# A change to a kernel

A Trainium2 kernel in raw Bass. Each change is traced through the code before it is run; then its result is given, and at the end why.

## The inputs

From the reference program:

~~~python
kernel_name = 'mk_seq_preln_d2_jaxref_r8_f60ef3'
~~~

The reference program's inputs, by name, type and shape:

~~~text
L0_attn_x: float32 [2, 1024, 128]
L0_attn_Wq: float32 [128, 128]
L0_attn_Wkv: float32 [128, 256]
L0_attn_Wo: float32 [128, 128]
L0_ffn_Wg: float32 [128, 16]
L0_ffn_bg: float32 [16]
L0_ffn_W1: float32 [16, 128, 512]
L0_ffn_b1: float32 [16, 512]
L0_ffn_W2: float32 [16, 512, 128]
L0_ffn_b2: float32 [16, 128]
L1_attn_W_in: float32 [128, 256]
L1_attn_conv_x_w: float32 [128, 1, 4]
L1_attn_conv_x_b: float32 [128]
L1_attn_conv_z_w: float32 [128, 1, 4]
L1_attn_conv_z_b: float32 [128]
L1_attn_W_q: float32 [128, 96]
L1_attn_W_k: float32 [128, 96]
L1_attn_W_v: float32 [128, 192]
L1_attn_W_g: float32 [128, 192]
L1_attn_W_gk: float32 [128, 4]
L1_attn_W_b: float32 [128, 4]
L1_attn_b_b: float32 [4]
L1_attn_A_log: float32 [4]
L1_attn_dt_bias: float32 [4]
L1_attn_g_norm_w: float32 [48]
L1_attn_W_so: float32 [192, 128]
L1_attn_W_out: float32 [256, 128]
L1_ffn_W_r: float32 [128, 128]
L1_ffn_W_k: float32 [128, 128]
L1_ffn_W_v: float32 [128, 128]
L1_ffn_mu_r: float32 [128]
L1_ffn_mu_k: float32 [128]
~~~

## The kernel

This version passes the check below. Parts that the changes do not touch are left out, as marked.

~~~python
from contextlib import ExitStack
import concourse.bass as bass
from concourse import mybir
F32 = mybir.dt.float32
BF16 = mybir.dt.bfloat16
I32 = mybir.dt.int32
U32 = mybir.dt.uint32
ALU = mybir.AluOpType
ACT = mybir.ActivationFunctionType
AX = mybir.AxisListType
P = 128
B, S, D = 2, 1024, 128
NT = B * S
NB = NT // P
BPB = S // P
EPS = 1e-5
H, HD = 16, 8
HG = 4
GR = H // HG
NU = B * GR
SCALE = HD ** -0.5
NPART = 3
Q_TERM = [0, 0, 0, 1, 1, 2]
K_TERM = [0, 1, 2, 0, 1, 0]
NTERM = len(Q_TERM)
KROWS = NTERM * HD
KROWS_M = KROWS + NPART
MASK_VAL = -50000.0
E, FF = 16, 512
CAP = -(-NT // E)
FC = FF // P
WSLOT = 4
CH = 32
NC = S // CH
GH, DK, DV = 4, 24, 48
def score_tiles():
    for a in range(HG // 2):
        for qb in range(BPB):
            n = (qb + 1) * P
            for k0 in range(0, n, 512):
                for j in range(2):
                    yield a, j, qb, k0, min(512, n - k0)
def prob_tiles():
    for c in range(S // 512):
        for kb in range(4 * c + 4):
            q0 = max(kb * P, c * 512)
            yield c, kb, q0, (c + 1) * 512 - q0
STILES = list(score_tiles())
PTILES = list(prob_tiles())
NS = len(STILES)
NPT = len(PTILES)
C0T = 4
S_COLS = sum(x[4] for x in STILES)
LEAD = 3072
SLOTS = [(kind, i) for i in range(NPT) for kind in ("p0", "p1", "v0", "v1")]
def v_halves(i):
    c, kb, q0, w = PTILES[i]
    first = q0 - c * 512
    mid = first if kb == 0 else first + (w // 2 + P - 1) // P * P
    return (first, mid), (mid, 512)
def slot_cost(kind, i):
    if kind[0] == "p":
        return 2 * PTILES[i][3] + (2 * P if PTILES[i][2] == PTILES[i][1] * P else 0)
    lo, hi = v_halves((i - 1) % NPT)[int(kind[1])]
    return 4 * (hi - lo)
def score_schedule():
    ahead, cols = 0, 0
    while cols < LEAD:
        cols += STILES[ahead][4]
        ahead += 1
    total = sum(slot_cost(*x) for x in SLOTS)
    counts, done, cost, cols = [], 0, 0, 0
    for x in SLOTS:
        cost += slot_cost(*x)
        while done < NS and cols + STILES[(ahead + done) % NS][4] / 2 <= S_COLS * cost / total:
            cols += STILES[(ahead + done) % NS][4]
            done += 1
        counts.append(done)
    assert done == NS
    return ahead, counts
AHEAD, SENT = score_schedule()
LAST = NS - AHEAD
TURN = {1: SLOTS.index(("v1", 1)), 0: SLOTS.index(("v1", 5))}
SPREAD = {1: SLOTS.index(("p1", 3)), 0: SLOTS.index(("p1", 7))}
PROJECT = SLOTS.index(("v1", 3))
TMAX = min(s for s in range(len(SLOTS)) if SENT[s] >= LAST) + 3
class Count:
    def __init__(self, eng, sem):
        self.eng, self.sem, self.n = eng, sem, 0
    def fence(self, ins):
        self.n += 1
        ins.then_inc(self.sem, 1)
        self.eng.wait_ge(self.sem, self.n)
def program(nc, t):
    ctx = ExitStack()
    with ctx:
        def sb(name, shape, dt, stack=ctx):
            return stack.enter_context(nc.sbuf_tensor(name, shape, dt))
        def sem(name):
            return ctx.enter_context(nc.semaphore(name))
        ps = ctx.enter_context(nc.psum_tensor("ps", [P, 8, 512], F32))
        def bank(i):
            return ps[:, i, :]
        X = sb("X", [P, NB, D], F32)
        XN = sb("XN", [P, NB, D], F32)
        XT = sb("XT", [P, NT], F32)
        bst = sb("bst", [P, NB, 6], F32)
        mv = sb("mv", [P, NB, 2], F32)
        ve = sb("ve", [P, NB], F32)
        rstd = sb("rstd", [P, NB], F32)
        neghalf = sb("neghalf", [P, 2 * NB * B], F32)
        ident = sb("ident", [P, P], F32)
        identb = sb("identb", [P, P], BF16)
        ones = sb("ones", [P, P], F32)
        x_tok = t["L0_attn_x"].rearrange("b (k p) d -> p (b k) d", p=P)
# ... lines 116 to 126 left out
        def ln_stats(v, q):
            for j in range(4 * q, 4 * q + 4):
                i = nc.vector.bn_stats(bst[:, j, :], X[:, j, :])
            v.fence(i)
            for j in range(4 * q, 4 * q + 4):
                i = nc.vector.bn_aggr(mv[:, j, :], bst[:, j, :])
            v.fence(i)
            nc.vector.tensor_scalar(ve[:, 4 * q:4 * q + 4], mv[:, 4 * q:4 * q + 4, 1], EPS, None,
                                    ALU.add).then_inc(ln_var, 1)
        def ln_power(pool, k, q):
            pool.wait_ge(ln_var, 4 * k + q + 1)
            nc.gpsimd.tensor_tensor(rstd[:, 4 * q:4 * q + 4], ve[:, 4 * q:4 * q + 4],
                                    neghalf[:, 0:4], ALU.pow).then_inc(ln_rstd, 1)
        def ln_apply(dve, k, q):
            dve.wait_ge(ln_rstd, 4 * k + q + 1)
            if k and q == 0:
                dve.wait_ge(ln_tr, 4 * k)
            for j in range(4 * q, 4 * q + 4):
                i = nc.vector.tensor_scalar(XN[:, j, :], X[:, j, :], mv[:, j, 0:1], rstd[:, j:j + 1],
                                            ALU.subtract, ALU.mult)
            i.then_inc(ln_xn, 1)
        def ln_transpose(pe, k, q, b):
            pe.wait_ge(ln_xn, 4 * k + q + 1)
            for j in range(4):
                i = nc.tensor.transpose(bank(b)[:, j * P:(j + 1) * P], XN[:, 4 * q + j, :], ident[:, :])
            i.then_inc(ln_tr, 1)
        def ln_copy(act, k, q, b):
            act.wait_ge(ln_tr, 4 * k + q + 1)
            nc.scalar.activation(XT[:, 512 * q:512 * q + 512], bank(b), ACT.Copy).then_inc(ln_xt, 1)
        W1s = sb("W1s", [P, WSLOT, FF], F32)
        W2s = sb("W2s", [P, WSLOT, FC, D], F32)
# ... lines 158 to 167 left out
        places = nc.dram_tensor("places", [2 * NT, D], F32, kind="Internal").ap()
        answers = nc.dram_tensor("answers", [NT, D], F32, kind="Internal").ap()
# ... lines 170 to 174 left out
        def expert_weights(sp, e):
            if e >= WSLOT:
                sp.wait_ge(b_y, e - WSLOT + 1)
            s = e % WSLOT
            sp.dma_start(W1s[:, s, :], t["L0_ffn_W1"][e]).then_inc(b_w[s], 16)
            sp.dma_start(W2s[:, s, :, :], t["L0_ffn_W2"][e].rearrange("(c p) d -> p c d", p=P)).then_inc(b_w[s], 16)
# ... lines 181 to 195 left out
        Wq = sb("Wq", [P, D], F32, actx)
        Wkv = sb("Wkv", [P, 2 * D], F32, actx)
        WoP = sb("WoP", [P, GR, D], F32, actx)
        selD = sb("selD", [P, HG], F32, actx)
        maskS = sb("maskS", [P, P], BF16, actx)
        maskT = sb("maskT", [P, P], BF16, actx)
        QP = sb("QP", [P, NPART, NT], BF16, actx)
        KP = sb("KP", [P, NPART, NT], BF16, actx)
        rem = sb("rem", [P, 3, 512], F32, actx)
        V = sb("V", [P, NB, D], F32, actx)
        QS = sb("QS", [P, GR, HG // 2, S], BF16, actx)
        KS = sb("KS", [P, 2, GR, HG // 2, S], BF16, actx)
        VX = sb("VX", [P, 2, BPB, HG, 32], F32, actx)
        PR = sb("PR", [P, 2, HG, 512], F32, actx)
        mx0 = sb("mx0", [P, 2, 2, HG // 2, BPB], F32, actx)
        mx1 = sb("mx1", [P, 2, 2, HG // 2, BPB // 2], F32, actx)
        m3 = sb("m3", [P, 2, 2, NPART, HG // 2 * BPB], BF16, actx)
        mr = sb("mr", [P, 2, 2, HG // 2 * BPB], F32, actx)
        MT = sb("MT", [NPART * HG * BPB, 2, P], BF16, actx)
        OT = sb("OT", [P, GR, S], F32, actx)
        RC = sb("RC", [P, 2, 4 * HG], F32, actx)
        Dq = nc.dram_tensor("Dq", [H, NTERM, HD, NT], BF16, kind="Internal").ap()
        Dk = nc.dram_tensor("Dk", [H, NTERM, HD, NT], BF16, kind="Internal").ap()
# ... lines 219 to 223 left out
        a_part = sem("a_part")
        a_vps = sem("a_vps")
        a_v = sem("a_v")
        a_dq = sem("a_dq")
        a_dk = sem("a_dk")
        a_stk = [sem(f"a_stk{i}") for i in range(GR)]
        a_s = sem("a_s")
        a_mx = sem("a_mx")
# ... lines 232 to 242 left out
        a_sp = sem("a_sp")
        a_on = sem("a_on")
        a_y = sem("a_y")
        a_x = sem("a_x")
        SB = (0, 1)
        PVB, MB = 6, 7
        def loads(sp):
            for i in range(4):
                sp.dma_start(X[:, 4 * i:4 * i + 4, :], x_tok[:, 4 * i:4 * i + 4, :]).then_inc(ld_x[i], 16)
            sp.dma_start(Wq[:, :], t["L0_attn_Wq"]).then_inc(ld_w, 16)
            sp.dma_start(Wkv[:, :], t["L0_attn_Wkv"]).then_inc(ld_w, 16)
            sp.wait_ge(a_wz, 1)
            wo = t["L0_attn_Wo"].rearrange("(g e d) n -> e d g n", g=GR, e=HG)
            for e in range(HG):
                sp.dma_start(WoP[32 * e:32 * e + HD, :, :], wo[e]).then_inc(ld_w, 16)
        def a_sync(sp):
            for b in range(B):
# ... lines 260 to 264 left out
                if b == 0:
                    for u in range(GR):
                        stack_loads(sp, u)
                    expert_constants(sp)
            max_rows(sp, 0)
            for u in range(NU):
                if u + 1 < NU:
                    max_rows(sp, u + 1)
                if u + GR < NU:
                    stack_loads(sp, u + GR)
        def stack_loads(sp, u):
            b, g = divmod(u, GR)
            sp.wait_ge(a_dq, 16 * NTERM * (b + 1))
            sp.wait_ge(a_dk, 16 * NTERM * (b + 1))
            if u == 0:
                sp.wait_ge(a_wz, 4)
            if u == GR:
                sp.wait_ge(b_zero, 1)
            if b:
                sp.wait_ge(a_pv, NPT * (u - GR + 1))
            for j in range(2):
                if b:
# ... lines 287 to 292 left out
        def max_rows(q, u):
            q.wait_ge(a_mt, u + 1)
            half = NPART * HG // 2 * BPB
            for j in range(2):
                q.dma_start(QS[64 * j + KROWS:64 * j + KROWS_M, u % GR, :, :].rearrange("n a (k p) -> n (a k) p", p=P),
                            MT[half * j:half * j + half, u % 2, :]).then_inc(a_mrow[u % 2], 16)
        def a_pool(pool, c):
            nc.gpsimd.memset(WoP[:, :, :], 0.0).then_inc(a_wz, 1)
            c.fence(nc.gpsimd.memset(ident[:, :], 0.0))
            nc.gpsimd.affine_select(out=ident[:, :], in_=ident[:, :], compare_op=ALU.not_equal, fill=1.0,
                                    base=0, pattern=[[-1, P]], channel_multiplier=1).then_inc(cst, 1)
            nc.gpsimd.memset(neghalf[:, :], -0.5).then_inc(cst, 1)
            for q in range(4):
                if q == 0:
                    pool.wait_ge(cst, 2)
                ln_power(pool, 0, q)
            c.fence(nc.gpsimd.memset(identb[:, :], 0.0))
            nc.gpsimd.affine_select(out=identb[:, :], in_=identb[:, :], compare_op=ALU.not_equal, fill=1.0,
                                    base=0, pattern=[[-1, P]], channel_multiplier=1).then_inc(cst, 1)
            pool.wait_ge(cst, 3)
# ... lines 313 to 329 left out
            c.fence(nc.gpsimd.memset(VX[:, :, :, :, HD:HD + 1], 1.0))
            for u in range(NU):
                b, g = divmod(u, GR)
                pool.wait_ge(a_v, 2 * (b + 1))
                if u >= 2:
                    pool.wait_ge(a_pv, NPT * (u - 1))
                nc.gpsimd.tensor_copy(
                    VX[:, u % 2, :, :, 0:HD],
                    V[:, b * BPB:(b + 1) * BPB, 32 * g:32 * g + 32].rearrange("p k (e d) -> p k e d", d=HD),
                ).then_inc(a_vx, 1)
        PIECES = [(c, w) for c in range(4) for w in range(2)]
        def a_pe(pe):
            pe.wait_ge(cst, 2)
            for c in range(4):
                ln_transpose(pe, 0, c, MB)
                pe.wait_ge(ln_xt, c + 1)
                if c == 0:
                    pe.wait_ge(ld_w, 96)
                for w in range(2):
                    n = 2 * c + w
                    if n >= 4:
                        pe.wait_ge(a_part, n - 3)
                    lhs = Wq[:, :] if w == 0 else Wkv[:, 0:D]
                    nc.tensor.matmul(bank(n % 4), lhs, XT[:, 512 * c:512 * c + 512],
                                     start=True, stop=True).then_inc(a_pps, 1)
                if c >= 2:
                    pe.wait_ge(a_v, c - 1)
                for j in range(4):
                    i = nc.tensor.matmul(bank(4 + c % 2)[:, j * P:(j + 1) * P],
                                         XT[:, (4 * c + j) * P:(4 * c + j + 1) * P], Wkv[:, D:2 * D],
                                         start=True, stop=True)
                i.then_inc(a_vps, 1)
            pe.wait_ge(cst, 7)
            pe.wait_ge(a_v, 4)
            for i in range(NS):
                score_piece(pe, 0, i)
            for i in range(AHEAD):
                score_piece(pe, 1, i)
                if i == 1:
                    transpose_max(pe, 0)
            for u in range(NU):
                pe.wait_ge(a_mrow[u % 2], 32 * (u // 2 + 1))
                pe.wait_ge(a_vx, u + 1)
                for s, (kind, i) in enumerate(SLOTS):
                    for k in range(SENT[s - 1] if s else 0, SENT[s]):
                        score_piece(pe, *stream(u, k))
                    n = NPT * u + i - 1
                    if kind[0] == "p":
                        prob_piece(pe, u, 2 * i + int(kind[1]))
                    elif n >= 0:
                        times_v(pe, n // NPT, n % NPT, int(kind[1]))
                    if s == TURN[1] and u >= 1:
                        turn_sums(pe, u - 1, 1)
                    if s == SPREAD[1] and u >= 1:
                        spread_sums(pe, u - 1, 1)
                    if s == PROJECT and u == GR:
                        project_out(pe, 0)
                    if s == TURN[0]:
                        turn_sums(pe, u, 0)
                    if s == SPREAD[0]:
                        spread_sums(pe, u, 0)
                    if s == TMAX and u + 1 < NU:
                        transpose_max(pe, u + 1)
            times_v(pe, NU - 1, NPT - 1, 0)
            times_v(pe, NU - 1, NPT - 1, 1)
            turn_sums(pe, NU - 1, 1)
            spread_sums(pe, NU - 1, 1)
            project_out(pe, 1)
        def stream(u, k):
            k += AHEAD
            return u + 1 + k // NS, k % NS
        def score_piece(pe, u, i):
            if u >= NU:
                return
            a, j, qb, k0, n = STILES[i]
            g = u % GR
            if i == 0:
                pe.wait_ge(a_stk[g], 16 * (4 if u < GR else 10))
            m = u * NS + i
            if m >= 2:
                pe.wait_ge(a_mx, m - 1)
            diag = k0 + n == (qb + 1) * P
            o = bank(4 + m % 2)
            mm = nc.tensor.matmul(o[:, 0:n], QS[:, g, a, qb * P:(qb + 1) * P], KS[:, j, g, a, k0:k0 + n],
                                  start=True, stop=not diag)
            if diag:
                mm = nc.tensor.matmul(o[:, n - P:n], identb[:, :], maskS[:, :], start=False, stop=True)
            mm.then_inc(a_s, 1)
        def transpose_max(pe, u):
            pe.wait_ge(a_m3, u + 1)
            if u >= 1:
                pe.wait_ge(a_mt, u)
            if u >= 1:
                pe.wait_ge(a_on, 2 * u - 1)
            nc.tensor.transpose(bank(MB).bitcast(BF16)[0:NPART * HG * BPB, 0:P],
                                m3[:, u % 2, :, :, :].rearrange("p j n k -> p (j n k)"), identb[:, :]).then_inc(a_mtp, 1)
        def prob_piece(pe, u, n):
            c, kb, q0, w = PTILES[n // 2]
            m = 2 * NPT * u + n
            if m >= 2:
                pe.wait_ge(a_p, m - 1)
            g = u % GR
            diag = q0 == kb * P
            for j in range(2):
                mm = nc.tensor.matmul(bank(2 * (n % 2) + j)[:, 0:w], KS[:, j, g, n % 2, kb * P:(kb + 1) * P],
                                      QS[:, g, n % 2, q0:q0 + w], start=True, stop=not diag)
            for j in range(2):
                if diag:
                    mm = nc.tensor.matmul(bank(2 * (n % 2) + j)[:, 0:P], identb[:, :], maskT[:, :],
                                          start=False, stop=True)
            mm.then_inc(a_st, 1)
        def times_v(pe, u, i, half):
            c, kb, q0, w = PTILES[i]
            last = 4 * c + 3
            lo, hi = v_halves(i)[half]
            if lo == hi:
                return
            pe.wait_ge(a_p, 2 * NPT * u + 2 * i + 2)
            if kb == 0 and 2 * u + c >= 1:
                pe.wait_ge(a_ot, 2 * u + c)
            first = q0 - c * 512
            for e in range(HG):
                mm = nc.tensor.matmul(bank(PVB)[32 * e:32 * e + 32, lo:hi],
                                      VX[:, u % 2, kb, e, :], PR[:, i % 2, e, lo - first:hi - first],
                                      start=kb == 0, stop=kb == last)
            if hi == 512:
                mm.then_inc(a_pv, 1)
        def turn_sums(pe, u, c):
            n = 2 * u + c
            pe.wait_ge(a_ot, n + 1)
            pe.wait_ge(a_mt, min(u + 1 + c, NU))
            if n >= 1:
                pe.wait_ge(a_on, n)
            if n == 2 * GR:
                pe.wait_ge(a_x, 2)
            for j in range(4):
                q0 = c * 512 + j * P
                mm = nc.tensor.matmul(bank(MB)[:, HG * j:HG * j + HG], OT[:, u % GR, q0:q0 + P], selD[:, :],
                                      start=True, stop=True)
            mm.then_inc(a_bc, 1)
        def spread_sums(pe, u, c):
            n = 2 * u + c
            pe.wait_ge(a_rc, n + 1)
            for j in range(4):
                for e in range(HG):
                    r = RC[:, n % 2, HG * j + e:HG * j + e + 1].to_broadcast([P, 32])
                    mm = nc.tensor.matmul(bank(MB)[32 * e:32 * e + 32, j * P:(j + 1) * P], r, ident[:, :],
                                          start=True, stop=True)
            mm.then_inc(a_sp, 1)
        def project_out(pe, b):
            pe.wait_ge(a_on, 8 * (b + 1))
            for k in range(2):
                if k or b:
                    pe.wait_ge(a_x, 2 * b + k)
                for j in range(4):
                    kb = 4 * k + j
                    for g in range(GR):
                        mm = nc.tensor.matmul(bank(MB)[:, j * P:(j + 1) * P], OT[:, g, kb * P:(kb + 1) * P],
                                              WoP[:, g, :], start=g == 0, stop=g == GR - 1)
                mm.then_inc(a_y, 1)
        def a_act(act):
            for n in range(len(PIECES) + 1):
                if n % 2 == 0 and n < 8:
                    ln_copy(act, 0, n // 2, MB)
                if n < len(PIECES):
                    part_hi(act, n)
                if n >= 1:
                    part_mid(act, n - 1)
                if n % 2 == 1:
                    q = n // 2
                    act.wait_ge(a_vps, q + 1)
                    nc.scalar.activation(V[:, 4 * q:4 * q + 4, :].rearrange("p k d -> p (k d)"),
                                         bank(4 + q % 2), ACT.Copy).then_inc(a_v, 1)
            copy_max(act, 0)
            for u in range(NU):
                for n in range(2 * NPT):
                    m = 2 * NPT * u + n
                    i = n // 2
                    c, kb, q0, w = PTILES[i]
                    if kb == 1 and n % 2 == 0 and c == 1:
                        copy_out(act, u, 0)
                    if kb == 1 and n % 2 == 0 and c == 0 and u >= 1:
                        copy_out(act, u - 1, 1)
                    act.wait_ge(a_st, m + 1)
                    if NPT * u + i >= 2:
                        act.wait_ge(a_pv, NPT * u + i - 1)
                    nc.scalar.activation(PR[:, i % 2, 2 * (n % 2):2 * (n % 2) + 2, 0:w],
                                         ps[:, 2 * (n % 2):2 * (n % 2) + 2, 0:w], ACT.Exp).then_inc(a_p, 1)
                    if n == max(2 * i2 + int(k[1]) for k, i2 in SLOTS[:TMAX + 1] if k[0] == "p") and u + 1 < NU:
                        copy_max(act, u + 1)
            copy_out(act, NU - 1, 1)
        def dst_parts(n):
            c, w = PIECES[n]
            return (QP if w == 0 else KP), slice(512 * c, 512 * c + 512), (SCALE if w == 0 else 1.0)
        def part_hi(act, n):
            dst, cols, s = dst_parts(n)
            act.wait_ge(a_pps, n + 1)
            nc.scalar.activation(dst[:, 0, cols], bank(n % 4), ACT.Copy, scale=s).then_inc(a_hi, 1)
        def part_mid(act, n):
            dst, cols, s = dst_parts(n)
            act.wait_ge(a_rem, n + 1)
            nc.scalar.activation(dst[:, 1, cols], rem[:, n % 3, :], ACT.Copy).then_inc(a_mid, 1)
        def copy_max(act, u):
            act.wait_ge(a_mtp, u + 1)
            if u >= 2:
                act.wait_ge(a_mrow[u % 2], 32 * (u // 2))
            nc.scalar.activation(MT[:, u % 2, :], bank(MB).bitcast(BF16)[0:NPART * HG * BPB, 0:P],
                                 ACT.Copy).then_inc(a_mt, 1)
        def copy_out(act, u, c):
            act.wait_ge(a_pv, NPT * u + (C0T if c == 0 else NPT))
            if u == GR:
                act.wait_ge(a_y, 2)
            nc.scalar.activation(OT[:, u % GR, c * 512:c * 512 + 512], bank(PVB), ACT.Copy).then_inc(a_ot, 1)
        def a_dve(dve, v):
            for q in range(4):
                dve.wait_ge(ld_x[q], 16)
                ln_stats(v, q)
            for n in range(len(PIECES) + 1):
                if n % 2 == 0 and n < 8:
                    ln_apply(dve, 0, n // 2)
                if n < len(PIECES):
                    dst, cols, s = dst_parts(n)
                    dve.wait_ge(a_hi, n + 1)
                    if n >= 3:
                        dve.wait_ge(a_part, n - 2)
                    nc.vector.scalar_tensor_tensor(rem[:, n % 3, :], bank(n % 4), s, dst[:, 0, cols],
                                                   ALU.mult, ALU.subtract).then_inc(a_rem, 1)
                if n >= 1:
                    dst, cols, s = dst_parts(n - 1)
                    dve.wait_ge(a_mid, n)
                    nc.vector.tensor_tensor(dst[:, 2, cols], rem[:, (n - 1) % 3, :], dst[:, 1, cols],
                                            ALU.subtract).then_inc(a_part, 1)
            for i in range(NS):
                reduce_piece(dve, 0, i)
            unit_max(dve, v, 0)
            for i in range(AHEAD):
                reduce_piece(dve, 1, i)
            for u in range(NU):
                for k in range(NS + 1):
                    if k == LAST and u + 1 < NU:
                        unit_max(dve, v, u + 1)
                    if k == SENT[TURN[1]] and u >= 1:
                        reciprocal(dve, u - 1, 1)
                    if k == SENT[SPREAD[1]] and u >= 1:
                        normalise(dve, u - 1, 1)
                    if k == SENT[PROJECT] and u == GR:
                        residual(dve, 0)
                    if k == SENT[TURN[0]]:
                        reciprocal(dve, u, 0)
                    if k == SENT[SPREAD[0]]:
                        normalise(dve, u, 0)
                    if k < NS:
                        reduce_piece(dve, *stream(u, k))
            reciprocal(dve, NU - 1, 1)
            normalise(dve, NU - 1, 1)
            residual(dve, 1)
        def reduce_piece(dve, u, i):
            if u >= NU:
                return
            a, j, qb, k0, n = STILES[i]
            m = u * NS + i
            if i == 0 and u >= 2:
                dve.wait_ge(a_mtp, u - 1)
            dve.wait_ge(a_s, m + 1)
            o = mx0[:, u % 2, j, a, qb:qb + 1] if k0 == 0 else mx1[:, u % 2, j, a, qb - 4:qb - 3]
            nc.vector.tensor_reduce(o, bank(4 + m % 2)[:, 0:n], AX.X, ALU.max).then_inc(a_mx, 1)
        def unit_max(dve, v, u):
            r = u % 2
            dve.wait_ge(a_mx, NS * (u + 1))
            v.fence(nc.vector.tensor_tensor(mx0[:, r, :, :, 4:8], mx0[:, r, :, :, 4:8], mx1[:, r, :, :, :], ALU.max))
            m = mx0[:, r, :, :, :].rearrange("p j a k -> p j (a k)")
            v.fence(nc.vector.tensor_scalar(m3[:, r, :, 0, :], m, -1.0, None, ALU.mult))
            v.fence(nc.vector.scalar_tensor_tensor(mr[:, r, :, :], m, -1.0, m3[:, r, :, 0, :], ALU.mult, ALU.subtract))
            v.fence(nc.vector.tensor_copy(m3[:, r, :, 1, :], mr[:, r, :, :]))
            nc.vector.tensor_tensor(m3[:, r, :, 2, :], mr[:, r, :, :], m3[:, r, :, 1, :], ALU.subtract).then_inc(a_m3, 1)
        def reciprocal(dve, u, c):
            n = 2 * u + c
            dve.wait_ge(a_bc, n + 1)
            nc.vector.reciprocal(RC[:, n % 2, :], bank(MB)[:, 0:4 * HG]).then_inc(a_rc, 1)
        def normalise(dve, u, c):
            n = 2 * u + c
            dve.wait_ge(a_sp, n + 1)
            o = OT[:, u % GR, c * 512:c * 512 + 512]
            nc.vector.tensor_tensor(o, bank(MB), o, ALU.mult).then_inc(a_on, 1)
        def residual(dve, b):
            for k in range(2):
                dve.wait_ge(a_y, 2 * b + k + 1)
                x = X[:, 8 * b + 4 * k:8 * b + 4 * k + 4, :].rearrange("p k d -> p (k d)")
                nc.vector.tensor_tensor(x, bank(MB), x, ALU.add).then_inc(a_x, 1)
        actx.close()
        cctx = ExitStack()
        NH = NC // 2 * B
        KTx = sb("KTx", [P, NH, P], F32, cctx)
        QGx = sb("QGx", [P, NH, P], F32, cctx)
        ATx = sb("ATx", [P, NH, P], F32, cctx)
        KDx = sb("KDx", [P, NH, P], F32, cctx)
        W2x = sb("W2x", [P, NH, P], F32, cctx)
        c_z = sem("c_z")
        bctx = ExitStack()
        trib = sb("trib", [P, P], BF16, bctx)
        oneb = sb("oneb", [P, P], BF16, bctx)
        iotae = sb("iotae", [P, NB, E], F32, bctx)
        itok = sb("itok", [P, NB], F32, bctx)
        first = sb("first", [P, E, NB], F32, bctx)
        lg = sb("lg", [P, NB, E], F32, bctx)
        lmax = sb("lmax", [P, NB], F32, bctx)
        lexp = sb("lexp", [P, NB, E], F32, bctx)
        lsum = sb("lsum", [P, NB], F32, bctx)
        gate = sb("gate", [P, NB], F32, bctx)
        cand = sb("cand", [P, NB, E], F32, bctx)
        cmin = sb("cmin", [P, NB], F32, bctx)
        oh = sb("oh", [P, NB, E], BF16, bctx)
        tot = sb("tot", [P, E, NB], F32, bctx)
        run = sb("run", [P, E, NB], F32, bctx)
# ... lines 644 to 651 left out
        BT = sb("BT", [P, E, D], F32, bctx)
        BTT = sb("BTT", [P, 2, P], F32, bctx)
        hs = sb("hs", [P, 2, FC, P], F32, bctx)
        YS = sb("YS", [P, E, D], F32, bctx)
        G = sb("G", [P, NB, D], F32, bctx)
# ... lines 657 to 675 left out
        def b_sync(sp):
# ... lines 677 to 682 left out
            for e in range(E):
                if e >= WSLOT:
                    expert_weights(sp, e)
                if e % 4 == 3 and e >= 2 * WSLOT - 1:
                    answers_out(sp, e // 4 - 1)
            answers_out(sp, 3)
        def answers_out(sp, i):
            sp.wait_ge(b_ys, 4 * i + 4)
            sp.dma_start(answers[512 * i:512 * i + 512, :].rearrange("(e p) d -> p e d", p=P),
                         YS[:, 4 * i:4 * i + 4, :]).then_inc(b_ans, 16)
        def b_pool(pool, c):
            pool.wait_ge(a_x, 4)
            c.fence(nc.gpsimd.memset(trib[:, :], 1.0))
            nc.gpsimd.affine_select(out=trib[:, :], in_=trib[:, :], compare_op=ALU.is_gt, fill=0.0,
# ... lines 697 to 719 left out
        def b_pe(pe):
# ... lines 721 to 724 left out
            for j in range(NB):
                if j % 4 == 0:
                    pe.wait_ge(ln_xt, 4 + j // 4 + 1)
                o = bank(2)[:, j * E:(j + 1) * E]
                mm = nc.tensor.matmul(o, XT[:, j * P:(j + 1) * P], Wg[:, :], start=True, stop=True)
            mm.then_inc(b_lg, 1)
            pe.wait_ge(b_oh, 1)
# ... lines 732 to 736 left out
            for e in range(E):
# ... lines 738 to 741 left out
                if e >= 2:
                    pe.wait_ge(b_ra, e - 1)
                    pe.wait_ge(b_rv, e - 1)
                else:
                    pe.wait_ge(b_idx, 1)
                    pe.wait_ge(b_b1, 2)
# ... lines 748 to 755 left out
        def hidden(e, f):
            return bank((2, 6)[e % 2] + f // 2)[:, f % 2 * P:(f % 2 + 1) * P]
        def expert_turn(pe, e):
            pe.wait_ge(b_ld[e // 4], 16)
            if e >= 2:
                pe.wait_ge(b_tt, e - 1)
            elif e == 0:
                pe.wait_ge(ln_xt, 8)
            nc.tensor.transpose(bank(e % 2)[:, 0:P], BT[:, e, :], ident[:, :]).then_inc(b_t, 1)
        def expert_answer(pe, e):
            pe.wait_ge(b_ra, e + 1)
            pe.wait_ge(b_rv, e + 1)
            if e >= 2:
                pe.wait_ge(b_ys, e - 1)
            o = bank(4 + e % 2)[:, 0:D]
            for f in range(FC):
                nc.tensor.matmul(o, hs[:, e % 2, f, :], W2s[:, e % WSLOT, f, :], start=f == 0, stop=False)
            nc.tensor.matmul(o, ones[0:1, :], b2r[:, e, :], start=False, stop=True).then_inc(b_y, 1)
        def b_act(act):
            for q in range(4):
                if q == 0:
                    act.wait_ge(a_y, 4)
                ln_copy(act, 1, q, (0, 1, 5, 6)[q])
            act.wait_ge(b_b1, 1)
# ... lines 780 to 797 left out
        def expert_copy(act, e):
            act.wait_ge(b_t, e + 1)
            if e >= 2:
                act.wait_ge(b_h, e - 1)
            nc.scalar.activation(BTT[:, e % 2, :], bank(e % 2)[:, 0:P], ACT.Copy).then_inc(b_tt, 1)
        def answer_copy(act, e):
            act.wait_ge(b_y, e + 1)
            nc.scalar.activation(YS[:, e, :], bank(4 + e % 2)[:, 0:D], ACT.Copy).then_inc(b_ys, 1)
        def b_dve(dve, v):
            dve.wait_ge(a_x, 4)
            for q in range(4):
                ln_stats(v, q)
# ... lines 810 to 814 left out
            def over(x):
                return x.unsqueeze(2).to_broadcast([P, NB, E])
# ... lines 817 to 863 left out
        HT = S // 2
        HC = NC // 2
        NPJ = 2 * DK + 2 * DV + 2
        PJG = 3
        NG = -(-NH // PJG)
        RW = DV + 32
        RG = 512 // RW
        NR = -(-NH // RG)
        LP_ = 1
        KQ = W1s[:, :, :].rearrange("p a b -> p (a b)").rearrange("p (n c) -> p n c", c=64)
        XS = W2s[:, :, :, :].rearrange("p a b c -> p (a b c)")
        ZS = XN[:, :, :].rearrange("p k d -> p (k d)")
        KN = XT[:, 0:NH * 32].rearrange("p (n k) -> p n k", k=32)
        QN = XT[:, NH * 32:2 * NH * 32].rearrange("p (n k) -> p n k", k=32)
        XC = sb("XC", [P, B, S + 3], F32, cctx)
        ZC = sb("ZC", [P, B, S + 3], F32, cctx)
        PJ = sb("PJ", [P, NH, NPJ], F32, cctx)
# ... lines 881 to 885 left out
        R = sb("R", [P, NH, RW], F32, cctx)
# ... lines 887 to 889 left out
        YT = ZC[:, :, 0:HT]
        Sx = sb("Sx", [P, B, 2, DV], F32, cctx)
        Win = sb("Win", [P, 2 * D], F32, cctx)
        WC = sb("WC", [P, GH, NPJ], F32, cctx)
        wgb = sb("wgb", [P, 2, GH], F32, cctx)
        WS = sb("WS", [P, 2, D], F32, cctx)
# ... lines 896 to 965 left out
        def band(h):
            return slice(32 * h, 32 * h + 32)
        def half_cols(b, hf):
            return slice(b * S + hf * HT, b * S + hf * HT + HT)
        def rowwise(x, w):
            return x.unsqueeze(2).to_broadcast([x.shape[0], NH, w])
        def c_loads(sp):
            sp.wait_ge(b_x, NB)
            sp.wait_ge(c_wz, 1)
            T = lambda n: t["L1_attn_" + n]
# ... lines 976 to 995 left out
        C_LD = 16 * (1 + 6 + 5 * GH + 1 + 4 + 1)
        def c_pool(pool, c):
# ... lines 998 to 1023 left out
            for hf in range(2):
# ... lines 1025 to 1033 left out
                if hf == 0:
                    pool.wait_ge(c_z, 5)
                else:
                    pool.wait_ge(c_w, NR)
                pool.wait_ge(c_mi, hf + 1)
# ... lines 1039 to 1063 left out
        def c_pe(pe):
# ... lines 1065 to 1068 left out
            for q in range(4):
                pe.wait_ge(ln_xt, 8 + q + 1)
                for w in range(2):
                    n = 2 * q + w
                    if n >= 4:
                        pe.wait_ge(c_xce, n - 3)
                    nc.tensor.matmul(bank(4 + n % 4), Win[:, w * D:(w + 1) * D], XT[:, 512 * q:512 * q + 512],
                                     start=True, stop=True).then_inc(c_xc, 1)
            for hf in range(2):
                pe.wait_ge(c_xs, 2)
                pe.wait_ge(c_wc, 1)
                for g in range(NG):
                    m = hf * NG + g
                    if m >= 2:
                        pe.wait_ge(c_pje, m - 1)
                    if hf == 1 and g == 0:
                        pe.wait_ge(c_oe, 4)
                    for i in range(min(PJG, NH - PJG * g)):
                        n = PJG * g + i
                        b, c = divmod(n, HC)
                        c0 = b * S + hf * HT + CH * c
                        for h in range(GH):
# ... lines 1091 to 1109 left out
                if hf == 0:
                    pe.wait_ge(c_dg, 1)
                    pe.wait_ge(c_xce, 8)
                    pe.wait_ge(c_gs, 1)
                    for q in range(4):
                        b, o = divmod(512 * q, S)
                        if q >= 1:
                            pe.wait_ge(c_zs, q)
                        for j in range(4):
                            mm = nc.tensor.matmul(bank(7), dgw[:, j, :], ZC[:, b, o + j:o + j + 512],
                                                  start=j == 0, stop=j == 3)
                        mm.then_inc(c_zp, 1)
                pe.wait_ge(c_tt, hf + 1)
                pe.wait_ge(c_r, 2 * hf + 2)
                for g in range(NR):
                    m = hf * NR + g
                    if g == 0:
                        pe.wait_ge(c_pje, NG * (hf + 1))
                    if m >= 2:
                        pe.wait_ge(c_we, m - 1)
                    for i in range(min(RG, NH - RG * g)):
                        n = RG * g + i
                        mm = nc.tensor.matmul(bank(g % 2)[:, i * RW:(i + 1) * RW], KTx[:, n, :], R[:, n, :],
                                              start=True, stop=True)
                    mm.then_inc(c_w, 1)
                for i in range(48):
                    keep_clock(6)
                pe.wait_ge(c_w2, hf + 1)
                pe.wait_ge(c_kd, GH * (hf + 1))
                pe.wait_ge(c_qx, hf + 1)
                pe.wait_ge(c_clr, 1)
                pe.wait_ge(c_we, NR * (hf + 1))
                pe.wait_ge(c_zs, 4)
                pe.wait_ge(c_at, hf + 1)
                for c in range(HC):
                    k = hf * HC + c
                    for i in range(4):
                        keep_clock(6 if c < 8 else 0)
                    for b in range(B):
                        if k:
                            pe.wait_ge(c_s[b], k)
                        nc.tensor.matmul(bank(2 + b)[:, 0:DV], W2x[:, b * HC + c, :], Sx[:, b, k % 2, :],
                                         start=True, stop=True).then_inc(c_x[b], 1)
                    for b in range(B):
                        n = b * HC + c
                        pe.wait_ge(c_u[b], k + 1)
                        nc.tensor.matmul(bank(4 + b)[:, 0:DV], KDx[:, n, :], Wd[:, n, 0:DV],
                                         start=True, stop=True).then_inc(c_sp[b], 1)
                        o = bank((6 if c < 8 else 0) + b)[:, c % 8 * DV:(c % 8 + 1) * DV]
                        nc.tensor.matmul(o, QGx[:, n, :], Sx[:, b, k % 2, :], start=True, stop=False)
                        nc.tensor.matmul(o, ATx[:, n, :], Wd[:, n, 0:DV], start=False, stop=True).then_inc(c_o[b], 1)
                pe.wait_ge(c_ot, hf + 1)
                for b in range(B):
                    pe.wait_ge(c_s[b], HC * (hf + 1))
                    pe.wait_ge(c_oe, 4 * hf + 4)
                    for j, x in enumerate((OT0, OT1)):
                        mm = nc.tensor.matmul(bank(2 + b), WS[:, j, :],
                                              x[:, b * HC:(b + 1) * HC, :].rearrange("p n t -> p (n t)"),
                                              start=j == 0, stop=j == 1)
                    mm.then_inc(c_y, 1)
                for b in range(B):
                    pe.wait_ge(c_ye, 2 * hf + b + 1)
                    for j in range(4):
                        o = bank(4 + b)[:, j * P:(j + 1) * P]
                        c0 = b * S + hf * HT + j * P
                        nc.tensor.matmul(o, YT[:, b, j * P:(j + 1) * P], Wou[:, 0, :], start=True, stop=False)
                        mm = nc.tensor.matmul(o, ZS[:, c0:c0 + P], Wou[:, 1, :], start=False, stop=True)
                    mm.then_inc(c_f, 1)
        def keep_clock(b):
            nc.tensor.matmul(bank(b)[:, 8 * DV:512], identb[:, :], identb[:, :], start=True, stop=True)
        def c_act(act, ca):
            act.wait_ge(c_ld, C_LD)
            for q in range(4):
                if q == 0:
                    act.wait_ge(b_lg, 1)
                ln_copy(act, 2, q, (0, 1, 2, 3)[q])
            for n in range(8):
                q, w = divmod(n, 2)
                b, o = divmod(512 * q, S)
                act.wait_ge(c_xc, n + 1)
                nc.scalar.activation((XC, ZC)[w][:, b, 1 + o:1 + o + 512], bank(4 + n % 4), ACT.Copy).then_inc(c_xce, 1)
            for b in range(B):
                act.wait_ge(c_cv, b + 1)
                nc.scalar.activation(XS[:, b * S:(b + 1) * S], XS[:, b * S:(b + 1) * S], ACT.Silu).then_inc(c_xs, 1)
            for hf in range(2):
                if hf:
                    act.wait_ge(c_gw, 1)
                for g in range(NG):
                    m = hf * NG + g
                    w = min(PJG, NH - PJG * g)
                    act.wait_ge(c_pj, m + 1)
                    if hf and g == 0:
                        act.wait_ge(c_ot, 1)
                    nc.scalar.activation(PJ[:, PJG * g:PJG * g + w, :].rearrange("p n c -> p (n c)"),
                                         bank(m % 2)[:, 0:w * NPJ], ACT.Copy).then_inc(c_pje, 1)
# ... lines 1205 to 1213 left out
                if hf == 0:
                    act.wait_ge(c_z, 5)
                else:
                    act.wait_ge(c_w, NR)
                for h in (0, 1):
# ... lines 1219 to 1239 left out
                for g in range(2):
                    for b in range(B):
                        act.wait_ge(c_o[b], hf * HC + 8 * g + 8)
                        n = b * HC + 8 * g
                        nc.scalar.activation(Os[:, n:n + 8, 0:DV],
                                             bank((6 if g == 0 else 0) + b)[:, 0:8 * DV].rearrange(
                                                 "p (n v) -> p n v", v=DV), ACT.Copy).then_inc(c_oe, 1)
                act.wait_ge(c_os, hf + 1)
# ... lines 1248 to 1254 left out
        def newton(v, y, x, w):
            v.fence(nc.vector.tensor_tensor(w, y, y, ALU.mult))
            v.fence(nc.vector.tensor_tensor(w, w, x, ALU.mult))
            v.fence(nc.vector.tensor_scalar(w, w, -0.5, 1.5, ALU.mult, ALU.add))
            v.fence(nc.vector.tensor_tensor(y, y, w, ALU.mult))
        def c_dve(dve, v):
# ... lines 1261 to 1280 left out
            for hf in range(2):
# ... lines 1282 to 1381 left out
                for b in range(B):
                    dve.wait_ge(c_f, 2 * hf + b + 1)
                    k0 = b * BPB + hf * 4
                    x = X[:, k0:k0 + 4, :].rearrange("p k d -> p (k d)")
                    nc.vector.tensor_tensor(x, bank(4 + b), x, ALU.add).then_inc(c_fx, 1)
        cctx.close()
        WT = sb("WT", [P, 3, D], F32)
        XP = sb("XP", [P, B, 1 + S], F32)
        XPW = sb("XPW", [P, 2, 2, 512], F32)
        XM = sb("XM", [P, 2, NT], F32)
        KA = sb("KA", [P, NT], F32)
        SG = sb("SG", [P, NB, D], F32)
# ... lines 1394 to 1406 left out
        def d_sync(sp):
            for q in range(4):
                sp.wait_ge(d_x, q + 1)
                sp.dma_start(out_tok[:, 4 * q:4 * q + 4, :], X[:, 4 * q:4 * q + 4, :]).then_inc(s_out, 16)
            sp.wait_ge(s_out, 64)
        def d_pool(pool):
            pool.wait_ge(c_fx, 4)
            nc.gpsimd.memset(XP[:, :, 0:1], 0.0).then_inc(d_pad, 1)
            for q in range(4):
                ln_power(pool, 3, q)
# ... lines 1417 to 1447 left out
        def d_act(act):
# ... lines 1449 to 1451 left out
            for q in range(5):
                if q < 4:
                    b, o = divmod(512 * q, S)
                    act.wait_ge(ln_tr, 12 + q + 1)
                    nc.scalar.activation(XP[:, b, 1 + o:1 + o + 512], bank(q), ACT.Copy).then_inc(ln_xt, 1)
# ... lines 1457 to 1468 left out
        def d_dve(dve, v):
# ... lines 1470 to 1476 left out
            for q in range(6):
                if q < 4:
                    b, o = divmod(512 * q, S)
                    for w in range(2):
                        dve.wait_ge(d_sh, 2 * q + w + 1)
# ... lines 1482 to 1500 left out
        def _(sp):
            loads(sp)
            a_sync(sp)
            b_sync(sp)
            c_loads(sp)
            d_sync(sp)
        @block.gpsimd
        def _(pool):
            c = Count(pool, s_pool)
            a_pool(pool, c)
            b_pool(pool, c)
            c_pool(pool, c)
            d_pool(pool)
        @block.scalar
        def _(act):
            a_act(act)
            b_act(act)
            c_act(act, Count(act, s_act))
            d_act(act)
        @block.tensor
        def _(pe):
            a_pe(pe)
            b_pe(pe)
            c_pe(pe)
            d_pe(pe)
        @block.vector
        def _(dve):
            v = Count(dve, s_dve)
            a_dve(dve, v)
            b_dve(dve, v)
            c_dve(dve, v)
            d_dve(dve, v)
def kernel(**inputs):
# ... lines 1534 to 1539 left out
    for name in inputs:
        a = _np.ascontiguousarray(inputs[name])
        arrays[f"in_{name}_dram"] = a
        tensors[name] = nc.dram_tensor(f"in_{name}_dram", a.shape, _mybir.dt.from_np(a.dtype),
                                       kind="ExternalInput").ap()
    tensors["out"] = nc.dram_tensor("out_0_dram", (B, S, D), _mybir.dt.float32, kind="ExternalOutput").ap()
# ... lines 1546 to 1549 left out
~~~

## The check

Each version is built for the chip and then run in the instruction-level simulator with its race detector on. The run must end, and the outputs must be finite and agree with the reference within bounds. A version can fail by a data race, a semaphore race, a deadlock, NaN or inf, wrong values, a read of memory that it has not written, or a refusal by the build. The simulator fills memory that was never written with NaN and refuses most reads of bytes that still belong to an earlier tile. The race detector takes semaphore waits and drains, with what follows from them, as order. Queue order serves between TensorE's matmuls and transposes, except in the row-tile case below; on another engine it does not order a compute instruction's write after an earlier compute instruction's read, whatever the distance. It also counts as data races, when nothing orders them, two engines on one PSUM bank and 32-partition quadrant, reads included; two matmuls from different row tiles of one tiling mode into one bank and quadrant; and two Pool instructions in which different Q7 cores both read or both write the same 16 partitions, the cores being counted from each operand's start partition. A wait on an engine's compute instruction covers its earlier compute instructions. Most reads of SBUF or PSUM bytes last written under another tensor's name are refused, padding included.

## Change 1, to the kernel above

~~~diff
--- before.py
+++ after.py
@@ -82,7 +82,7 @@
 LAST = NS - AHEAD
 TURN = {1: SLOTS.index(("v1", 1)), 0: SLOTS.index(("v1", 5))}
 SPREAD = {1: SLOTS.index(("p1", 3)), 0: SLOTS.index(("p1", 7))}
-PROJECT = SLOTS.index(("v1", 3))
+PROJECT = SLOTS.index(("v0", 3))
 TMAX = min(s for s in range(len(SLOTS)) if SENT[s] >= LAST) + 3
 class Count:
     def __init__(self, eng, sem):
@@ -352,13 +352,15 @@
                     lhs = Wq[:, :] if w == 0 else Wkv[:, 0:D]
                     nc.tensor.matmul(bank(n % 4), lhs, XT[:, 512 * c:512 * c + 512],
                                      start=True, stop=True).then_inc(a_pps, 1)
-                if c >= 2:
-                    pe.wait_ge(a_v, c - 1)
-                for j in range(4):
-                    i = nc.tensor.matmul(bank(4 + c % 2)[:, j * P:(j + 1) * P],
-                                         XT[:, (4 * c + j) * P:(4 * c + j + 1) * P], Wkv[:, D:2 * D],
-                                         start=True, stop=True)
-                i.then_inc(a_vps, 1)
+                if c % 2:
+                    for h in (c - 1, c):
+                        if h >= 2:
+                            pe.wait_ge(a_v, h - 1)
+                        for j in range(4):
+                            i = nc.tensor.matmul(bank(4 + h % 2)[:, j * P:(j + 1) * P],
+                                                 XT[:, (4 * h + j) * P:(4 * h + j + 1) * P], Wkv[:, D:2 * D],
+                                                 start=True, stop=True)
+                        i.then_inc(a_vps, 1)
             pe.wait_ge(cst, 7)
             pe.wait_ge(a_v, 4)
             for i in range(NS):
@@ -382,8 +384,8 @@
                         turn_sums(pe, u - 1, 1)
                     if s == SPREAD[1] and u >= 1:
                         spread_sums(pe, u - 1, 1)
-                    if s == PROJECT and u == GR:
-                        project_out(pe, 0)
+                    if PROJECT <= s < PROJECT + BPB and u == GR:
+                        project_out(pe, 0, s - PROJECT)
                     if s == TURN[0]:
                         turn_sums(pe, u, 0)
                     if s == SPREAD[0]:
@@ -394,7 +396,8 @@
             times_v(pe, NU - 1, NPT - 1, 1)
             turn_sums(pe, NU - 1, 1)
             spread_sums(pe, NU - 1, 1)
-            project_out(pe, 1)
+            for kb in range(BPB):
+                project_out(pe, 1, kb)
         def stream(u, k):
             k += AHEAD
             return u + 1 + k // NS, k % NS
@@ -476,16 +479,16 @@
                     mm = nc.tensor.matmul(bank(MB)[32 * e:32 * e + 32, j * P:(j + 1) * P], r, ident[:, :],
                                           start=True, stop=True)
             mm.then_inc(a_sp, 1)
-        def project_out(pe, b):
-            pe.wait_ge(a_on, 8 * (b + 1))
-            for k in range(2):
+        def project_out(pe, b, kb):
+            k, j = divmod(kb, 4)
+            if j == 0:
+                pe.wait_ge(a_on, 8 * (b + 1))
                 if k or b:
                     pe.wait_ge(a_x, 2 * b + k)
-                for j in range(4):
-                    kb = 4 * k + j
-                    for g in range(GR):
-                        mm = nc.tensor.matmul(bank(MB)[:, j * P:(j + 1) * P], OT[:, g, kb * P:(kb + 1) * P],
-                                              WoP[:, g, :], start=g == 0, stop=g == GR - 1)
+            for g in range(GR):
+                mm = nc.tensor.matmul(bank(MB)[:, j * P:(j + 1) * P], OT[:, g, kb * P:(kb + 1) * P],
+                                      WoP[:, g, :], start=g == 0, stop=g == GR - 1)
+            if j == 3:
                 mm.then_inc(a_y, 1)
         def a_act(act):
             for n in range(len(PIECES) + 1):
@@ -495,8 +498,7 @@
                     part_hi(act, n)
                 if n >= 1:
                     part_mid(act, n - 1)
-                if n % 2 == 1:
-                    q = n // 2
+                for q in {4: (0,), 5: (1,), 8: (2, 3)}.get(n, ()):
                     act.wait_ge(a_vps, q + 1)
                     nc.scalar.activation(V[:, 4 * q:4 * q + 4, :].rearrange("p k d -> p (k d)"),
                                          bank(4 + q % 2), ACT.Copy).then_inc(a_v, 1)
@@ -572,8 +574,9 @@
                         reciprocal(dve, u - 1, 1)
                     if k == SENT[SPREAD[1]] and u >= 1:
                         normalise(dve, u - 1, 1)
-                    if k == SENT[PROJECT] and u == GR:
-                        residual(dve, 0)
+                    for i in range(2):
+                        if k == SENT[PROJECT + 4 * i + 3] and u == GR:
+                            residual(dve, 0, i)
                     if k == SENT[TURN[0]]:
                         reciprocal(dve, u, 0)
                     if k == SENT[SPREAD[0]]:
@@ -582,7 +585,8 @@
                         reduce_piece(dve, *stream(u, k))
             reciprocal(dve, NU - 1, 1)
             normalise(dve, NU - 1, 1)
-            residual(dve, 1)
+            for k in range(2):
+                residual(dve, 1, k)
         def reduce_piece(dve, u, i):
             if u >= NU:
                 return
@@ -611,11 +615,10 @@
             dve.wait_ge(a_sp, n + 1)
             o = OT[:, u % GR, c * 512:c * 512 + 512]
             nc.vector.tensor_tensor(o, bank(MB), o, ALU.mult).then_inc(a_on, 1)
-        def residual(dve, b):
-            for k in range(2):
-                dve.wait_ge(a_y, 2 * b + k + 1)
-                x = X[:, 8 * b + 4 * k:8 * b + 4 * k + 4, :].rearrange("p k d -> p (k d)")
-                nc.vector.tensor_tensor(x, bank(MB), x, ALU.add).then_inc(a_x, 1)
+        def residual(dve, b, k):
+            dve.wait_ge(a_y, 2 * b + k + 1)
+            x = X[:, 8 * b + 4 * k:8 * b + 4 * k + 4, :].rearrange("p k d -> p (k d)")
+            nc.vector.tensor_tensor(x, bank(MB), x, ALU.add).then_inc(a_x, 1)
         actx.close()
         cctx = ExitStack()
         NH = NC // 2 * B
@@ -1132,8 +1135,6 @@
                         mm = nc.tensor.matmul(bank(g % 2)[:, i * RW:(i + 1) * RW], KTx[:, n, :], R[:, n, :],
                                               start=True, stop=True)
                     mm.then_inc(c_w, 1)
-                for i in range(48):
-                    keep_clock(6)
                 pe.wait_ge(c_w2, hf + 1)
                 pe.wait_ge(c_kd, GH * (hf + 1))
                 pe.wait_ge(c_qx, hf + 1)
@@ -1143,8 +1144,6 @@
                 pe.wait_ge(c_at, hf + 1)
                 for c in range(HC):
                     k = hf * HC + c
-                    for i in range(4):
-                        keep_clock(6 if c < 8 else 0)
                     for b in range(B):
                         if k:
                             pe.wait_ge(c_s[b], k)
@@ -1175,8 +1174,6 @@
                         nc.tensor.matmul(o, YT[:, b, j * P:(j + 1) * P], Wou[:, 0, :], start=True, stop=False)
                         mm = nc.tensor.matmul(o, ZS[:, c0:c0 + P], Wou[:, 1, :], start=False, stop=True)
                     mm.then_inc(c_f, 1)
-        def keep_clock(b):
-            nc.tensor.matmul(bank(b)[:, 8 * DV:512], identb[:, :], identb[:, :], start=True, stop=True)
         def c_act(act, ca):
             act.wait_ge(c_ld, C_LD)
             for q in range(4):
~~~

### Trace

1. The hunks, in order.
 - `PROJECT` moves from `("v1", 3)` to `("v0", 3)`: a slot index used by PE and DVE.
 - `a_pe`, first loop: the V matmuls (banks 4, 5; `a_vps`; wait on `a_v`) run in pairs after odd `c`.
 - `a_pe`, slots: `project_out(pe, 0, s - PROJECT)` runs on eight slots, one kb each (bank MB = 7, `OT`, `WoP`, `a_on`, `a_x`, `a_y`).
 - `a_pe`, tail: a loop over kb for batch 1, and the new `project_out` body.
 - `a_act`: V copies move to n = 4, 5, 8 (`a_v`).
 - `a_dve`: `residual` is split by k and called at `SENT[PROJECT + 4*i + 3]`; it touches `X`, MB, `a_y`, `a_x`.
 - `c_pe`: both `keep_clock` loops and the function go.

2. V pairing, PE side. With c = 0, PE transposes into bank 7, waits `ln_xt` 1 and issues pieces 0 and 1. With c = 1 it issues pieces 2 and 3, then h = 0 into bank 4 and h = 1 into bank 5, giving `a_vps` 1 and 2 with no wait. With c = 2, pieces 4 and 5 wait `a_part` 1 and 2. With c = 3, pieces 6 and 7 wait `a_part` 3 and 4; then h = 2 waits `a_v` 1 and h = 3 waits `a_v` 2. The inputs are `XT` columns from `512*h`, all copied before `ln_xt` h+1, which PE has passed.

3. V pairing, ACT side. Can ACT block before giving PE what it needs? At n = 4, ACT runs `ln_copy` 2 (needs PE's c = 2 transpose, which follows `a_vps` 2 with no V wait), `part_hi(4)` (needs `a_pps` 5, which needs `a_part` 1), `part_mid(3)`, then V q = 0 (needs `a_vps` 1, long given). At n = 5 comes V q = 1. PE's c = 3 pieces need `a_part` 3 and 4, which come from DVE after `a_mid` 3 and 4, raised by ACT at n = 3 and n = 4. Then `a_v` 1 and 2 release h = 2 and 3. At n = 8, `part_mid(7)` precedes V q = 2 and 3, so DVE's last `a_mid` 8 is not held. No cycle.

4. Banks 4 and 5. Does h = 2 overwrite bank 4 before its copy? `pe.wait_ge(a_v, h - 1)` with h = 2 requires the q = 0 copy; h = 3 requires q = 1 for bank 5. Scores reuse these banks after `pe.wait_ge(a_v, 4)`. Each V quarter is still written once, in order, so Pool's wait `2 * (b + 1)` still means q = 0, 1 and then q = 2, 3.

5. Slot numbers. `PTILES` has 4 + 8 = 12 entries, and slots are four per i. `TURN[1]` = 7, `SPREAD[1]` = 13, `PROJECT` = 14, so the kbs run in slots 14 to 21; `TURN[0]` = 23 and `SPREAD[0]` = 29. The eight slots fit between the spread at 13 and the turn at 23. `transpose_max(5)` waits `a_on` 9, a `normalise(4, 0)` product that follows slot 29's spread, so it cannot fall between.

6. kb = 0 at slot 14. Bank 7 holds the spread of slot 13, which DVE reads in `normalise(3, 1)`, n = 7, raising `a_on` to 8. The code waits `a_on` 8 at j == 0, so the read is finished and all of `OT` for batch 0 is normalised. DVE reaches that normalise at k == `SENT[13]`, after reducing only pieces PE already sent. PE's slot-14 score pieces may need reductions past it, but `a_sp` 8 was issued in slot 13.

7. Between kbs 1 to 3 there is no wait, but only PE touches bank 7 there: DVE's residual waits for `a_y` 1, raised at j == 3 in slot 17. Interleaved scores use banks 4 and 5, probabilities 0 to 3, values 6. The Trainium skill's PSUM page says a first matmul clears bits over its whole bank and quadrants; each kb's four-matmul group closes before the next starts, so the clear costs nothing.

8. kb = 4 at slot 18 waits `a_x` 1. DVE calls `residual(dve, 0, 0)` at k == `SENT[17]`; all those pieces have been sent, and `a_y` 1 was issued at slot 17. Any slot-18 score piece needing a later reduction finds the residual able to finish. Second half: slot 21 raises `a_y` 2, DVE runs `residual(0, 1)` at `SENT[21]`, and `turn_sums(4, 0)` at 23 waits `a_x` 2. If SENT values coincide, the DVE text order is normalise, residual 0, residual 1, reciprocal, matching PE.

9. Does the later `a_y` 2 trap ACT? `copy_out` for u == GR waits `a_y` 2 before ACT's n = 10 (i = 5, c = 1, kb = 1). PE must reach slot 21 without anything from ACT after n = 9. Slot 20 is `p0, 5`: n = 10 waits `a_p` through n = 8. Slot 21 is `p1, 5`: n = 11 waits through n = 9. Slots 18 and 19 are `times_v(4, 3)`: the first half waits through n = 7, and the second is empty and returns at `if lo == hi`. ACT's own n = 9 needs `a_pv` 51, from `times_v(4, 2)` in slots 14 and 15. After prob n = 11, slot 21 runs kb = 7 and raises `a_y` 2. The next reader of ACT's copy is `times_v(4, 4)` in slot 23, wanting `a_ot` 9 after that. One slot later this would close a cycle; here it is open.

10. Does that copy overwrite `OT[:, 0, 0:512]` while kbs 0 to 3 read it? `act.wait_ge(a_y, 2)` covers PE's earlier matmuls, all eight kbs included. Later `OT` copies (u = 5 on) follow on ACT after that wait.

11. Batch 1 tail. kb = 0 waits `a_on` 16 and `a_x` 2; kb = 4 waits `a_x` 3. DVE's residuals wait `a_y` 3 and 4, so totals stay `a_y` 4 and `a_x` 4, which phase B's waits `a_y` 4 and `a_x` 4 expect. `mm` is bound in the same call before `j == 3` uses it.

12. `keep_clock`. The removed loops carried no wait and no increment, only writes to columns 384 to 511 of banks 6 and 0. ACT reads `0:8 * DV`, columns 0 to 383, each written by `QGx` with `start=True` and then `ATx`. Could those written bits have mattered? `start=True` resets its own bits, so no. The waits after the loops stay. Printed lines hold no other call; omitted parts of `c_pe` and `d_pe` cannot be judged.

13. Weighing: no fault was met. The riskiest new access is the spread-out read of `OT` with the later `a_y` 2. It is closed against a race by `copy_out`'s wait and against deadlock by slot 21 needing only exponentials through n = 9. The forecast is that the version passes.

Verdict before the run: it passes the check (chance of passing: 93 in 100).

### Result

The version passed the check.

## Why change 1 passed

A near version deadlocked:

~~~text
DeadlockException: Deadlock detected!
simulate(): machine quiescent with 51 timeline(s) still parked — deadlock:
  core 0 I-186: parked on SemWait { wait: SyncWait { sync_type: semaphore, id: 142, ant_name: Some("a_mt"), wait_mode: sem_ge_imm, wait_value: Some(6), wait_reg: None }, receive_overhead_ns: 0 }
  core 0 I-357: parked on SemWait { wait: SyncWait { sync_type: semaphore, id: 147, ant_name: Some("a_pv"), wait_mode: sem_ge_imm, wait_value: Some(60), wait_reg: None }, receive_overhead_ns: 35 }
[cut]
~~~

From that version to this one:

~~~diff
--- before.py
+++ after.py
@@ -83,5 +83,5 @@
 TURN = {1: SLOTS.index(("v1", 1)), 0: SLOTS.index(("v1", 5))}
 SPREAD = {1: SLOTS.index(("p1", 3)), 0: SLOTS.index(("p1", 7))}
-PROJECT = SLOTS.index(("p0", 4))
+PROJECT = SLOTS.index(("v0", 3))
 TMAX = min(s for s in range(len(SLOTS)) if SENT[s] >= LAST) + 3
 class Count:
~~~

The place most easily broken is the last projection slot of batch 0. `copy_out(act, 4, 0)` holds ACT on `act.wait_ge(a_y, 2)`, and PE raises `a_y` 2 only at kb = 7. PE also runs `times_v(pe, 4, 4, 1)` in slot 23, where `pe.wait_ge(a_ot, 2 * u + c)` asks for `a_ot` 9, which that same `copy_out` raises. So kb = 7 must be issued before that wait.

With `PROJECT = SLOTS.index(("v0", 3))` the kbs take slots 14 to 21, and slot 21 needs exponentials only through n = 9, which precede the copy on ACT.

The near version's `SLOTS.index(("p0", 4))` is 16, so kb = 7 fell in slot 23, where the code calls `times_v` before `project_out`. PE waits for `a_ot` 9, ACT for `a_y` 2, and neither moves.

The printed message names neither of these waits. Its `a_pv` 60 (likely Pool's u = 6 wait) and `a_mt` 6 (likely `max_rows` for unit 5) fit a stop inside unit 4, where `a_pv` stands at 52 and `copy_max(act, 5)` is not reached. The rule comes from the code: a wait cannot precede, on its own queue, the work that lets it be met.

On a chip. No chip run of this version is shown, and a pass in the simulator leaves that open.

The trace in hindsight. The forecast was right, and step 9 decided it by finding the `a_y` 2 and `a_ot` 9 loop that the near version closes.

Step 9 has two false statements. "One slot later this would close a cycle" is wrong: one slot later kb = 7 is in slot 22, where `times_v(4, 4)` has an empty first half and returns at `if lo == hi`; the loop closes two slots later, at slot 23 (slot 22 not run). "The next reader of ACT's copy is `times_v(4, 4)`" is wrong: it reads `VX` and `PR` and waits on `a_ot` before rewriting bank 6; `turn_sums(4, 0)` reads `OT`.

The pass bears out the V pairing of steps 2 to 4 and the `keep_clock` removal, whose omitted surroundings step 12 left open.

To carry over. When work is spread over later slots of an in-order queue, find the slot of its final increment and check that no earlier wait on that queue, in the same slot too, depends on an engine held for that increment.
